# A change to a kernel

A Trainium2 kernel in raw Bass. Each change is traced through the code before it is run; then its result is given, and at the end why.

## The inputs

From the reference program:

~~~python
kernel_name = 'mk_adj_resnorm_d4_adj_r2_62e921'
~~~

The reference program's inputs, by name, type and shape:

~~~text
x: float32 [64, 128, 128]
adj: float32 [64, 128, 128]
L0_gnn_Wq: float32 [128, 128]
L0_gnn_Wk: float32 [128, 128]
L0_gnn_Wv: float32 [128, 128]
L1_gnn_W_l: float32 [128, 128]
L1_gnn_W_r: float32 [128, 128]
L1_gnn_w_attn: float32 [16]
L2_gnn_W1: float32 [256, 128]
L2_gnn_b1: float32 [128]
L2_gnn_W2: float32 [128, 128]
L2_gnn_b2: float32 [128]
L2_gnn_gamma: float32 [128]
L2_gnn_beta: float32 [128]
L3_gnn_weight: float32 [128, 128]
L3_gnn_bias: float32 [128]
~~~

## The kernel

This version passes the check below. Parts that the changes do not touch are left out, as marked.

~~~python
from contextlib import ExitStack
import concourse.bass as bass
from concourse import mybir
F32 = mybir.dt.float32
ALU = mybir.AluOpType
ACT = mybir.ActivationFunctionType
AX = mybir.AxisListType
P = 128
B = 64
HEADS = 8
HF = P // HEADS
SLOPE = 0.2
# ... lines 13 to 19 left out
TILES = 10
ECAP = TILES * P
CHUNK = 512
CHUNKS = -(-ECAP // CHUNK)
Q = 4
# ... lines 25 to 31 left out
class Steps:
    def __init__(self, eng, sem, base=0):
        self.eng, self.sem, self.base, self.n = eng, sem, base, 0
    def add(self, instruction):
        instruction.then_inc(self.sem, 1)
        self.n += 1
    def wait(self):
        self.eng.wait_ge(self.sem, self.base + self.n)
def layer0(nc, e):
    c = ExitStack()
    with c:
        def sb(name, shape, dt=F32):
            return c.enter_context(nc.sbuf_tensor("a_" + name, shape, dt))
        def sem(name):
            return c.enter_context(nc.semaphore("a_" + name))
        cur, ident = e.cur, e.ident
        xin = sb("xin", [P, 2, G, P])
# ... lines 49 to 56 left out
        top = sb("top", [P, 2, G])
# ... lines 58 to 62 left out
        res = sb("res", [P, G, P])
# ... lines 64 to 66 left out
        xT_mm, xT_ok, t_mm, t_ok, xv_mm, xv_ok, s_mm = (sem(k) for k in (
            "xT_mm", "xT_ok", "t_mm", "t_ok", "xv_mm", "xv_ok", "s_mm"))
        top_ok, ex_ok, pr_ok, prT_mm, prT_ok, o_mm, cen_ok, sq_ok = (sem(k) for k in (
            "top_ok", "ex_ok", "pr_ok", "prT_mm", "prT_ok", "o_mm", "cen_ok", "sq_ok"))
        res_ok, seq_f, seq_b = sem("res_ok"), sem("seq_f"), sem("seq_b")
# ... lines 72 to 84 left out
        with nc.Block() as block:
# ... lines 86 to 97 left out
            def _(pe):
                def front(n, b):
# ... lines 100 to 104 left out
                    m.then_inc(xT_mm, 1)
# ... lines 106 to 119 left out
                def back(n, b):
# ... lines 121 to 128 left out
                    if not (isinstance(n, int) and n == 0):
                        pe.wait_ge(res_ok, n)
                    for g in range(G):
                        m = pe.matmul(bO[:, P * g:P * g + P], prT[:, b, g, :], xv[:, b, g, :], start=True, stop=True)
                    m.then_inc(o_mm, 1)
                pipeline(pe, front, back)
            @block.scalar
            def _(act):
                def front(n, b):
                    act.wait_ge(xT_mm, n + 1)
                    if not isinstance(n, int) or n >= 2:
                        act.wait_ge(s_mm, n - 1)
                    act.copy(xT[:, b, :, :], grp(bX)).then_inc(xT_ok, 1)
                    act.wait_ge(xv_mm, n + 1)
                    if not isinstance(n, int) or n >= 2:
                        act.wait_ge(o_mm, n - 1)
                    act.copy(xv[:, b, :, :], grp(bV)).then_inc(xv_ok, 1)
# ... lines 146 to 151 left out
                def back(n, b):
                    act.wait_ge(prT_mm, n + 1)
                    act.copy(prT[:, b, :, :], grp(bP)).then_inc(prT_ok, 1)
                    act.wait_ge(cen_ok, n + 1)
                    for g in range(G):
# ... lines 157 to 160 left out
                        act.activation(junk[:, :], cur[:, n * G + g, :], ACT.Square,
                                       accum_out=e.sqsum[:, bass.ds(n * G + g, 1)]).then_inc(sq_ok, 1)
                pipeline(act, front, back)
            @block.vector
            def _(v):
                def front(n, b):
# ... lines 167 to 179 left out
                    v.tensor_reduce(top[:, b, :], sm[:, b, :, :], AX.X, ALU.max, negate=True).then_inc(top_ok, 1)
# ... lines 181 to 186 left out
                def back(n, b):
# ... lines 188 to 197 left out
                    v.wait_ge(o_mm, n + 1)
                    v.tensor_tensor(res[:, :, :], grp(bO), xin[:, b, :, :], ALU.add).then_inc(res_ok, 1)
                    v.wait_ge(res_ok, n + 1)
# ... lines 201 to 204 left out
                    v.tensor_tensor(cur[:, bass.ds(n * G, G), :], res[:, :, :],
                                    mean[:, :].unsqueeze(2).broadcast_to([P, G, P]), ALU.subtract).then_inc(cen_ok, 1)
# ... lines 207 to 211 left out
        def sem(name):
            return c.enter_context(nc.semaphore("p_" + name))
# ... lines 214 to 247 left out
def packed_buffers(nc, c, tag, slots):
# ... lines 249 to 251 left out
    def sem(name):
        return c.enter_context(nc.semaphore(tag + name))
# ... lines 254 to 257 left out
    s.after = sb("after", [P, ECAP])
    s.SI = sb("SI", [P, 2, ECAP], F32R)
    s.SJ = sb("SJ", [P, slots, ECAP], F32R)
    s.SIT = sb("SIT", [P, slots, TILES, P])
    s.xin = sb("xin", [P, 2, P])
    s.xT = sb("xT", [P, P])
    s.hi = sb("hi", [P, 2, 2 * P], F32R)
    s.lo = sb("lo", [P, 2, 2 * P], F32R)
    s.junk = sb("junk", [P, P])
    s.mean = sb("mean", [P, Q])
    s.res = sb("res", [P, Q, P])
    s.a_in = [sem(f"a_in{b}") for b in range(2)]
    s.x_seq = sem("x_seq")
    s.x_ok = sem("x_ok")
    s.seq_p = sem("seq_p")
    s.c_ok = sem("c_ok")
    s.si_ok = sem("si_ok")
    s.c_mm = sem("c_mm")
    s.sj_ok = sem("sj_ok")
    s.s_mm = sem("s_mm")
    s.sit_ok = sem("sit_ok")
    s.xT_mm = sem("xT_mm")
# ... lines 280 to 291 left out
def tiles(k):
    return range(4 * k, min(4 * k + 4, TILES))
def every_step(eng, step, extra):
    for pos in range(8):
        step(0, pos, False)
    with eng.Fori(1, B // 8 - 1) as K:
        for pos in range(8):
            step(K, pos, True)
    for n in range(B - 8, B + extra):
        step(n // 8, n % 8, False)
def load_adjacency(sp, e, s):
    for n in range(2):
        sp.dma_start(s.ain[:, n, :], e.adj_v[:, n, :]).then_inc(s.a_in[n], 16)
    with sp.Fori(1, B // 2) as k:
        for b in range(2):
            sp.wait_ge(s.c_ok, 2 * k + b - 1)
            sp.dma_start(s.ain[:, b, :], e.adj_v[:, 2 * k + b, :]).then_inc(s.a_in[b], 16)
# ... lines 309 to 319 stand in the diff
    first, end = e.first[:, bass.ds(n, 1)], e.end[:, bass.ds(n, 1)]
    v.wait_ge(s.a_in[b], 16 * (4 * K + pos // 2) + 16)
    q.add(v.tensor_tensor_scan(s.number[:, :], e.ones[:, :], s.ain[:, b, :], first, ALU.mult, ALU.add))
    if late:
        v.wait_ge(s.c_mm, 3 * n - 3)
    q.wait()
    v.tensor_tensor(s.C[:, b, :], s.number[:, :], s.ain[:, b, :], ALU.mult).then_inc(s.c_ok, 1)
    q.add(v.tensor_scalar(s.after[:, :], e.number1[:, :], first, None, ALU.is_gt))
    if late:
        for sem in si_users:
            v.wait_ge(sem, 3 * n - 3)
    q.wait()
    v.scalar_tensor_tensor(s.SI[:, b, :], e.number1[:, :], end, s.after[:, :], ALU.is_le, ALU.mult).then_inc(s.si_ok, 1)
def split_low(v, s, ring, K, pos, late, hi_count):
    n = 8 * K + pos
    v.wait_ge(s.hi_ok, hi_count * n + hi_count)
    if late:
# ... lines 337 to 347 left out
def transpose_rows(pe, e, s, bank, pos, k):
    for j in tiles(k):
        m = pe.transpose(bank[:, P * (j - 4 * k):P * (j - 4 * k) + P], s.SI[:, pos % 2, P * j:P * j + P].bitcast(F32),
                         e.ident[:, :])
    m.then_inc(s.s_mm, 1)
def evacuate_rows(act, s, ring, K, pos):
    n = 8 * K + pos
    for k in range(CHUNKS):
        act.wait_ge(s.s_mm, 3 * n + k + 1)
        act.copy(s.SIT[:, pos % s.slots, tiles(k).start:tiles(k).stop, :],
                 ring[k][:, 0:width(k)].rearrange("p (j i) -> p j i", i=P)).then_inc(s.sit_ok, 1)
def gather_pairs(pe, s, bank, pos, k):
    w, cs, b = width(k), chunk(k), pos % 2
    pe.matmul(bank[:, 0:w], s.hi[:, b, 0:P], s.SJ[:, pos % s.slots, cs], start=True, stop=False)
    pe.matmul(bank[:, 0:w], s.lo[:, b, 0:P], s.SJ[:, pos % s.slots, cs], start=False, stop=False)
    pe.matmul(bank[:, 0:w], s.hi[:, b, P:2 * P], s.SI[:, b, cs], start=False, stop=False)
    pe.matmul(bank[:, 0:w], s.lo[:, b, P:2 * P], s.SI[:, b, cs], start=False, stop=True).then_inc(s.u_mm, 1)
def centre(v, e, s, z, i):
    z.add(v.tensor_reduce(s.mean[:, :], s.res[:, :, :], AX.X, ALU.add))
    z.wait()
    z.add(v.tensor_scalar(s.mean[:, :], s.mean[:, :], 1.0 / P, None, ALU.mult))
    z.wait()
    v.tensor_tensor(e.cur[:, bass.ds(Q * i, Q), :], s.res[:, :, :], s.mean[:, :].unsqueeze(2).broadcast_to([P, Q, P]),
                    ALU.subtract).then_inc(s.cen_ok, 1)
def squares(act, e, s, i):
    act.wait_ge(s.cen_ok, i + 1)
    for q in range(Q):
        act.wait_ge(s.sq_ok, Q * i + q + 1)
        act.activation(s.junk[:, :], e.cur[:, Q * i + q, :], ACT.Square,
                       accum_out=e.sqsum[:, bass.ds(Q * i + q, 1)]).then_inc(s.sq_ok, 1)
def layer1_packed(nc, e):
    c = ExitStack()
    with c:
        def sb(name, shape, dt=F32):
            return c.enter_context(nc.sbuf_tensor("b_" + name, shape, dt))
        def sem(name):
            return c.enter_context(nc.semaphore("b_" + name))
        LAG = 5
        W = P + HEADS
        H = Q * HEADS
# ... lines 388 to 394 left out
        top = sb("top", [H, ECAP])
        aT = sb("aT", [P, 2, TILES, H])
        wt = sb("wt", [P, 2, TILES, W])
# ... lines 398 to 408 left out
        at_ok = sem("at_ok")
        g_mm = sem("g_mm")
        w_ok = sem("w_ok")
        wa_ok = sem("wa_ok")
        o_mm = sem("o_mm")
        os_ok = sem("os_ok")
        seq_c = sem("seq_c")
        ring = e.banks[0:3]
        bU = e.banks[3:5]
# ... lines 418 to 420 left out
        def prepared(n, inner):
            return inner or n + 1 < B
        def summed(n, inner):
            return inner or LAG <= n < B + LAG
        def softened(n, pos, inner):
            return pos % Q == 0 and (inner or Q <= n <= B)
        def finished(n, pos, inner):
            return pos % Q == 1 and (inner or n >= Q + LAG)
        def batches(K, pos):
            return 8 // Q * K + pos // Q
        def softmaxes(K, pos):
            return 8 // Q * K + (pos - LAG) // Q + 1
        def parity(pos):
            return ((pos - LAG) // Q) % 2
        with nc.Block() as block:
            @block.sync
            def _(sp):
                load_adjacency(sp, e, s)
            @block.gpsimd
            def _(pool):
                pool.memset(s.junk[:, :], 0.0).then_inc(s.sq_ok, 1)
                pool.memset(mark[:, 0:1], 0.0).then_inc(pad_ok, 1)
                pool.memset(mark[:, ECAP:ECAP + 1], 0.0).then_inc(pad_ok, 1)
                normalise_x(pool, e, s, 0, 0, False)
                def step(K, pos, inner):
                    n = 8 * K + pos
                    m, b, q = n - LAG, (pos - LAG) % 2, (pos - LAG) % Q
                    if prepared(n, inner):
                        normalise_x(pool, e, s, K, pos + 1, inner or n >= 1)
                    if summed(n, inner):
# ... lines 451 to 457 stand in the diff
                pe.wait_ge(s.x_ok, 1)
                pe.transpose(ring[0][:, 0:P], s.xin[:, 0, :], e.ident[:, :]).then_inc(s.xT_mm, 1)
                pe.wait_ge(s.xT_ok, 1)
                pe.matmul(ring[1][:, 0:2 * P], s.xT[:, :], e.WlrT[:, :, :], start=True, stop=True).then_inc(s.p_mm, 1)
                def step(K, pos, inner):
                    n = 8 * K + pos
                    m, ms = n - LAG, (pos - LAG) % 8
                    A, N, S = scored(n, inner), prepared(n, inner), summed(n, inner)
                    if A:
# ... lines 467 to 469 left out
                        if inner or n > LAG:
# ... lines 471 to 474 left out
                        if inner or n > LAG:
# ... lines 476 to 482 left out
                    if N:
                        pe.wait_ge(s.x_ok, n + 2)
                        pe.wait_ge(s.sit_ok, 3 * n + 1)
                        pe.transpose(ring[0][:, 0:P], s.xin[:, (pos + 1) % 2, :], e.ident[:, :]).then_inc(s.xT_mm, 1)
# ... lines 487 to 516 left out
                    if A:
                        if pos % Q == 1 and (inner or n > Q):
                            pe.wait_ge(at_ok, batches(K, pos))
                        gather(0)
                        gather(1)
                    if S:
                        pe.wait_ge(w_ok, 3 * m + 3)
                        pe.wait_ge(wa_ok, m + 1)
                        for j in range(TILES):
                            d = pe.matmul(ring[2][:, 0:W], s.SIT[:, ms, j, :], wt[:, (pos - LAG) % 2, j, :],
                                          start=(j == 0), stop=(j == TILES - 1))
                        d.then_inc(o_mm, 1)
# ... lines 529 to 535 left out
                    if softened(n, pos, inner):
                        i = batches(K, pos)
                        pe.wait_ge(ex_ok, i)
                        if A:
# ... lines 540 to 547 stand in the diff
            def _(act):
                def project(K, pos, late, reuse):
                    n = 8 * K + pos
                    act.wait_ge(s.xT_mm, n + 1)
                    act.copy(s.xT[:, :], ring[0][:, 0:P]).then_inc(s.xT_ok, 1)
                    act.wait_ge(s.p_mm, n + 1)
                    if late:
                        act.wait_ge(s.u_mm, 3 * n - 3)
                    act.copy(s.hi[:, pos % 2, :], ring[1][:, 0:2 * P]).then_inc(s.hi_ok, 1)
                    if reuse:
                        act.wait_ge(g_mm, 3 * n - 21)
                    act.copy(grs[:, pos % 8, :], ring[1][:, P:2 * P]).then_inc(s.hi_ok, 1)
                project(0, 0, False, False)
                def step(K, pos, inner):
                    n = 8 * K + pos
                    m = n - LAG
                    i = batches(K, pos)
                    if softened(n, pos, inner):
                        act.wait_ge(e_mm, 3 * n)
                        if inner or n > Q:
                            act.wait_ge(z_ok, i - 1)
                        act.copy(es[:, :], bE[0:2 * H, 0:ECAP]).then_inc(es_ok, 1)
                    if scored(n, inner):
                        if inner or n >= 8:
                            act.wait_ge(o_mm, n - 7)
                        evacuate_rows(act, s, ring, K, pos)
                    if prepared(n, inner):
                        project(K, pos + 1, inner or n + 1 >= 2, inner or n + 1 >= 8)
                    if scored(n, inner):
                        for k in range(CHUNKS):
                            act.wait_ge(s.u_mm, 3 * n + k + 1)
                            if inner or 3 * n + k >= 2:
                                act.wait_ge(v_ok, 3 * n + k - 1)
                            b = (pos + k) % 2
                            act.mul(t[:, b, 0:width(k)], bU[b][:, 0:width(k)], SLOPE).then_inc(t_ok, 1)
                    if summed(n, inner):
                        act.wait_ge(o_mm, m + 1)
                        if (pos - LAG) % Q == 0 and (inner or m >= Q):
                            act.wait_ge(s.cen_ok, i - 1)
                        act.copy(os[:, (pos - LAG) % Q, :], ring[2][:, 0:W]).then_inc(os_ok, 1)
                    if softened(n, pos, inner):
                        act.wait_ge(z_ok, i)
                        act.activation(top[:, :], top[:, :], ACT.Exp).then_inc(ex_ok, 1)
                        for h in range(2):
                            act.wait_ge(at_mm, 2 * i - 1 + h)
                            d = act.copy(aT[:, (pos // Q + 1) % 2, TILES // 2 * h:TILES // 2 * (h + 1), :],
                                         bU[(pos + CHUNKS + h) % 2][:, 0:TILES // 2 * H].rearrange("p (j c) -> p j c", c=H))
                        d.then_inc(at_ok, 1)
                    if finished(n, pos, inner):
                        squares(act, e, s, i - 2)
                every_step(act, step, LAG + 2)
            @block.vector
            def _(v):
                prepare_edges(v, e, s, 0, 0, False, ())
                split_low(v, s, ring, 0, 0, False, 2)
                def step(K, pos, inner):
# ... lines 604 to 610 left out
                    if prepared(n, inner):
                        prepare_edges(v, e, s, K, pos + 1, inner or n + 1 >= 2, (s.s_mm, e_mm))
                    if summed(n, inner):
                        v.wait_ge(at_ok, softmaxes(K, pos))
                        if inner or m >= 2:
                            v.wait_ge(o_mm, m - 1)
                        for k in range(CHUNKS):
                            r = len(tiles(k))
                            v.wait_ge(g_mm, 3 * m + k + 1)
                            att = aT[:, parity(pos), 4 * k:4 * k + r, HEADS * q:HEADS * (q + 1)]
                            v.tensor_tensor(wt[:, b, 4 * k:4 * k + r, 0:P].rearrange("p r (h f) -> p r h f", h=HEADS),
                                            ring[(k + 1) % 3][:, 0:P * r].rearrange("p (r h f) -> p r h f", r=r, h=HEADS),
                                            att.unsqueeze(3).broadcast_to([P, r, HEADS, HF]), ALU.mult).then_inc(w_ok, 1)
                    if finished(n, pos, inner):
                        z = Steps(v, seq_c, 6 * (i - 2))
                        v.wait_ge(os_ok, n - LAG)
                        z.add(v.reciprocal(rden[:, :, :], os[:, :, P:W]))
                        z.wait()
                        z.add(v.tensor_tensor(s.res[:, :, :].rearrange("p q (h f) -> p q h f", h=HEADS),
                                              os[:, :, 0:P].rearrange("p q (h f) -> p q h f", h=HEADS),
                                              rden[:, :, :].unsqueeze(3).broadcast_to([P, Q, HEADS, HF]), ALU.mult))
                        z.wait()
                        z.add(v.scalar_tensor_tensor(s.res[:, :, :], s.res[:, :, :], SLOPE, s.res[:, :, :], ALU.mult, ALU.max))
                        z.wait()
                        z.add(v.tensor_tensor(s.res[:, :, :], s.res[:, :, :], e.cur[:, bass.ds(Q * (i - 2), Q), :], ALU.add))
                        z.wait()
                        centre(v, e, s, z, i - 2)
                    if prepared(n, inner):
                        split_low(v, s, ring, K, pos + 1, inner or n + 1 >= 2, 2)
                    if scored(n, inner):
                        for k in range(CHUNKS):
                            v.wait_ge(t_ok, 3 * n + k + 1)
# ... lines 643 to 645 left out
                            v.tensor_tensor(vv[:, b, 0:w], bU[b][:, 0:w], t[:, b, 0:w], ALU.max).then_inc(v_ok, 1)
                    if softened(n, pos, inner):
                        z = Steps(v, seq_z, 3 * (i - 1))
                        v.wait_ge(es_ok, i)
                        v.wait_ge(pad_ok, 2)
                        z.add(v.tensor_tensor(mark[:, 1:ECAP], es[H:2 * H, 1:ECAP], es[H:2 * H, 0:ECAP - 1], ALU.subtract))
                        z.wait()
                        z.add(v.tensor_tensor_scan(run[:, :], mark[:, 0:ECAP], es[0:H, :], LOWEST, ALU.add, ALU.max))
# ... lines 654 to 659 left out
                        v.tensor_tensor(top[:, :], es[0:H, :], top[:, :], ALU.subtract).then_inc(z_ok, 1)
                every_step(v, step, LAG + 2)
def layer2_packed(nc, e):
    c = ExitStack()
    with c:
        def sb(name, shape, dt=F32):
            return c.enter_context(nc.sbuf_tensor("c_" + name, shape, dt))
        def sem(name):
            return c.enter_context(nc.semaphore("c_" + name))
# ... lines 669 to 672 left out
        z = sb("z", [P, 2, TILES, P])
# ... lines 674 to 678 left out
        root_ok = sem("root_ok")
        inv_ok = sem("inv_ok")
        z_ok = sem("z_ok")
        o_mm = sem("o_mm")
        o_read = sem("o_read")
        seq_c = sem("seq_c")
        res_ok = sem("res_ok")
        ring = e.banks[0:3]
        bU = e.banks[3:5]
        bY = e.banks[5:7]
        bO = e.banks[7]
        def gathered(n, inner):
            return inner or n < B
        def prepared(n, inner):
            return inner or n + 1 < B
        def summed(n, inner):
            return inner or 1 <= n <= B
# ... lines 696 to 699 left out
        with nc.Block() as block:
            @block.sync
            def _(sp):
                load_adjacency(sp, e, s)
            @block.gpsimd
            def _(pool):
                pool.memset(s.junk[:, :], 0.0).then_inc(s.sq_ok, 1)
                normalise_x(pool, e, s, 0, 0, False)
                def step(K, pos, inner):
                    n = 8 * K + pos
                    if prepared(n, inner):
                        normalise_x(pool, e, s, K, pos + 1, inner or n >= 1)
                every_step(pool, step, 0)
            @block.tensor
            def _(pe):
                pe.wait_ge(s.x_ok, 1)
                pe.transpose(ring[0][:, 0:P], s.xin[:, 0, :], e.ident[:, :]).then_inc(s.xT_mm, 1)
                pe.wait_ge(s.xT_ok, 1)
                pe.matmul(ring[1][:, 0:2 * P], s.xT[:, :], e.W1s[:, :, :], start=True, stop=True).then_inc(s.p_mm, 1)
                def step(K, pos, inner):
                    n = 8 * K + pos
                    A, N, S = gathered(n, inner), prepared(n, inner), summed(n, inner)
# ... lines 722 to 734 left out
                    if N:
                        pe.wait_ge(s.x_ok, n + 2)
                        pe.wait_ge(s.sit_ok, 3 * n + 1)
                        pe.transpose(ring[0][:, 0:P], s.xin[:, (pos + 1) % 2, :], e.ident[:, :]).then_inc(s.xT_mm, 1)
# ... lines 739 to 755 left out
                    if S:
# ... lines 757 to 764 left out
                        d.then_inc(o_mm, 1)
# ... lines 766 to 774 left out
                every_step(pe, step, 2)
            @block.scalar
            def _(act):
                def project(K, pos, late):
                    n = 8 * K + pos
                    act.wait_ge(s.xT_mm, n + 1)
                    act.copy(s.xT[:, :], ring[0][:, 0:P]).then_inc(s.xT_ok, 1)
                    act.wait_ge(s.p_mm, n + 1)
                    if late:
                        act.wait_ge(s.u_mm, 3 * n - 3)
                    act.copy(s.hi[:, pos % 2, :], ring[1][:, 0:2 * P]).then_inc(s.hi_ok, 1)
                project(0, 0, False)
                def step(K, pos, inner):
                    n = 8 * K + pos
                    def rectify(k):
                        b = (pos + k) % 2
                        act.wait_ge(s.u_mm, 3 * n + k + 1)
                        if inner or 3 * n + k >= 2:
                            act.wait_ge(y_mm, 3 * n + k - 1)
                        act.activation(h[:, b, 0:width(k)], bU[b][:, 0:width(k)], ACT.Relu,
                                       bias=e.b1c[:, 0:1]).then_inc(h_ok, 1)
                    def square(k):
                        b = (pos + k) % 2
                        act.wait_ge(y_mm, 3 * n + k + 1)
                        if inner or 3 * n + k >= 2:
                            act.wait_ge(sum_ok, 3 * n + k - 1)
                        act.activation(ysq[:, b, 0:width(k)], bY[b][:, 0:width(k)], ACT.Square).then_inc(ysq_ok, 1)
                    def root(k):
                        r = len(tiles(k))
                        act.wait_ge(sum_ok, 3 * n + k + 1)
                        sd = var[:, (pos + k) % 2, 0:r]
                        act.activation(sd, sd, ACT.Sqrt, bias=e.eps[:, 0:1], scale=1.0 / P).then_inc(root_ok, 1)
                    if gathered(n, inner):
                        if inner or n >= 2:
                            act.wait_ge(o_mm, n - 1)
                        evacuate_rows(act, s, ring, K, pos)
                        rectify(0)
                        rectify(1)
                    if prepared(n, inner):
                        project(K, pos + 1, inner or n + 1 >= 2)
                    if gathered(n, inner):
                        square(0)
                        rectify(2)
                        square(1)
                        root(0)
                        square(2)
                        root(1)
                        root(2)
                    if finished(n, pos, inner):
                        squares(act, e, s, batches(K, pos) - 1)
                every_step(act, step, 2)
            @block.vector
            def _(v):
                prepare_edges(v, e, s, 0, 0, False, ())
                split_low(v, s, ring, 0, 0, False, 1)
                def step(K, pos, inner):
# ... lines 831 to 838 left out
                    def scale(k):
# ... lines 840 to 843 left out
                        v.tensor_tensor(z[:, pos % 2, 4 * k:4 * k + r, :], bY[b][:, 0:width(k)].rearrange("p (j f) -> p j f", f=P),
                                        var[:, b, 0:r].unsqueeze(2).broadcast_to([P, r, P]), ALU.mult).then_inc(z_ok, 1)
                    if gathered(n, inner):
                        if inner or n >= 2:
                            v.wait_ge(s.u_mm, 3 * n - 3)
                        number_edges(v, e, s, ring, K, pos)
                    if prepared(n, inner):
                        prepare_edges(v, e, s, K, pos + 1, inner or n + 1 >= 2, (s.s_mm, s.u_mm))
                    if finished(n, pos, inner):
                        i = batches(K, pos) - 1
                        q = Steps(v, seq_c, 4 * i)
                        v.wait_ge(o_mm, n - 1)
                        v.tensor_tensor(s.res[:, :, :], bO[:, :].rearrange("p (q f) -> p q f", f=P),
                                        e.gam[:, :].unsqueeze(1).broadcast_to([P, Q, P]), ALU.mult).then_inc(o_read, 1)
                        q.add(v.tensor_tensor(bb[:, :, :], e.bet[:, :].unsqueeze(1).broadcast_to([P, Q, P]),
                                              e.deg[:, 0, bass.ds(Q * i, Q)].unsqueeze(2).broadcast_to([P, Q, P]), ALU.mult))
                        q.wait()
                        v.wait_ge(o_read, i + 1)
                        q.add(v.tensor_tensor(s.res[:, :, :], s.res[:, :, :], bb[:, :, :], ALU.add))
                        q.wait()
                        v.tensor_tensor(s.res[:, :, :], s.res[:, :, :], e.cur[:, bass.ds(Q * i, Q), :], ALU.add).then_inc(res_ok, 1)
                        v.wait_ge(res_ok, i + 1)
                        centre(v, e, s, q, i)
                    if prepared(n, inner):
                        split_low(v, s, ring, K, pos + 1, inner or n + 1 >= 2, 1)
                    if gathered(n, inner):
                        if inner or n >= 2:
                            v.wait_ge(o_mm, n - 1)
                        total(0)
                        total(1)
                        scale(0)
                        total(2)
                        scale(1)
                        scale(2)
                every_step(v, step, 2)
class Masks:
    pass
def dense_masks(nc, c, e):
# ... lines 882 to 893 left out
    with nc.Block() as block:
        @block.gpsimd
        def _(pool):
# ... lines 897 to 900 left out
            pool.affine_select(out=m.Rep[:, :, :], in_=m.Rep[:, :, :], compare_op=ALU.not_equal, fill=1.0,
                               base=0, pattern=[[-1, P], [0, HEADS]], channel_multiplier=1).then_inc(masks, 1)
            pool.affine_select(out=m.RepT[:, :, :], in_=m.RepT[:, :, :], compare_op=ALU.is_ge, fill=0.0,
                               base=0, pattern=[[P, NRT], [-HEADS, P]], channel_multiplier=1).then_inc(masks, 1)
            pool.wait_ge(masks, 5)
            pool.affine_select(out=m.RepT[:, :, :], in_=m.RepT[:, :, :], compare_op=ALU.is_ge, fill=0.0,
                               base=HEADS - 1, pattern=[[-P, NRT], [HEADS, P]], channel_multiplier=-1).then_inc(masks, 1)
        @block.tensor
        def _(pe):
            pe.transpose(banks[1][0:HEADS, 0:P], e.hsel[:, :], e.ident[:, :]).then_inc(heads_mm, 1)
# ... lines 911 to 913 left out
        def _(v):
            v.wait_ge(masks, 3)
            v.tensor_scalar(m.Wpad[:, P - HEADS:P], e.hsel[:, :], e.wcol[:, 0:1], None, ALU.mult)
            v.tensor_copy(rep8[:, :].rearrange("k (r h) -> k r h", h=HEADS),
                          e.ident[0:HEADS, 0:HEADS].unsqueeze(1).broadcast_to([HEADS, RT, HEADS])).then_inc(made, 1)
            v.wait_ge(heads_mm, 1)
            v.tensor_copy(hselT[:, :], banks[1][0:HEADS, 0:P]).then_inc(made, 1)
# ... lines 921 to 924 left out
def layer1_dense(nc, e):
    c = ExitStack()
    with c:
        def sb(name, shape, dt=F32):
            return c.enter_context(nc.sbuf_tensor("gb_" + name, shape, dt))
        def sem(name):
            return c.enter_context(nc.semaphore("gb_" + name))
        cur, ident = e.cur, e.ident
        ain = sb("ain", [P, P])
        xin = sb("xin", [P, P])
# ... lines 935 to 942 left out
        top = sb("top", [P, 1])
        ex = sb("ex", [P, P])
        den = sb("den", [P, 1])
        aT = sb("aT", [P, P])
        od = sb("od", [P, P])
        res = sb("res", [P, P])
        mean = sb("mean", [P, 1])
        junk = sb("junk", [P, P])
        (a_in, x_ok, xT_mm, xT_ok, g_mm, gT_ok, lk_ok, lk_used, e_mm, rep_mm, arep_ok, top_ok, ex_ok, a_ok, aT_mm, aT_ok,
         o_mm, od_ok, out_mm, cen_ok, sq_ok, seq_g, seq_s, seq_t) = (sem(k) for k in (
# ... lines 953 to 958 left out
        with nc.Block() as block:
# ... lines 960 to 966 left out
            def _(pe):
                with pe.Fori(0, B) as n:
                    pe.wait_ge(x_ok, n + 1)
                    pe.transpose(bX[:, 0:P], xin[:, :], ident[:, :]).then_inc(xT_mm, 1)
# ... lines 971 to 976 left out
                    for t in range(NRT):
# ... lines 978 to 989 left out
                        pe.transpose(bT[:, 0:P], ex[:, :], ident[:, :]).then_inc(aT_mm, 1)
                        pe.wait_ge(aT_ok, m + 1)
                        pe.matmul(bO[:, 0:P], aT[:, :], gr[:, :], start=True, stop=True).then_inc(o_mm, 1)
# ... lines 993 to 995 left out
            def _(act):
                with act.Fori(0, B) as n:
                    act.wait_ge(xT_mm, n + 1)
                    act.copy(xT[:, :], bX[:, 0:P]).then_inc(xT_ok, 1)
                    act.wait_ge(g_mm, n + 1)
                    act.copy(gT[:, :, :], bG[:, 0:2 * P].rearrange("p (a f) -> p a f", a=2)).then_inc(gT_ok, 1)
                    act.copy(gr[:, :], bG[:, 2 * P:3 * P]).then_inc(seq_g, 1)
                    act.wait_ge(seq_g, n + 1)
                    for t in range(NRT):
                        m = NRT * n + t
                        act.wait_ge(top_ok, m + 1)
                        act.activation(ex[:, :], sc[:, :], ACT.Exp, bias=top[:, 0:1], accum_out=den[:, 0:1]).then_inc(ex_ok, 1)
                        act.wait_ge(aT_mm, m + 1)
                        act.copy(aT[:, :], bT[:, 0:P]).then_inc(aT_ok, 1)
                    act.wait_ge(cen_ok, n + 1)
                    act.activation(junk[:, :], cur[:, n, :], ACT.Square, accum_out=e.sqsum[:, bass.ds(n, 1)]).then_inc(sq_ok, 1)
                    act.wait_ge(sq_ok, n + 1)
            @block.vector
            def _(v):
                with v.Fori(0, B) as n:
                    v.tensor_copy(xin[:, :], cur[:, n, :]).then_inc(x_ok, 1)
                    v.wait_ge(gT_ok, n + 1)
                    v.wait_ge(seq_g, n + 1)
                    for t in range(NRT):
                        m = NRT * n + t
                        for k in range(RT // RS):
# ... lines 1022 to 1033 left out
                            v.scalar_tensor_tensor(lk[:, b, :, :], u[:, b, :, :], SLOPE, u[:, b, :, :],
                                                   ALU.mult, ALU.max).then_inc(lk_ok, 1)
# ... lines 1036 to 1066 left out
def layer2_dense(nc, e):
    c = ExitStack()
    with c:
        def sb(name, shape, dt=F32):
            return c.enter_context(nc.sbuf_tensor("gc_" + name, shape, dt))
        def sem(name):
            return c.enter_context(nc.semaphore("gc_" + name))
        cur, ident = e.cur, e.ident
        ain = sb("ain", [P, P])
        aT = sb("aT", [P, P])
        xin = sb("xin", [P, P])
# ... lines 1078 to 1086 left out
        res = sb("res", [P, P])
# ... lines 1088 to 1196 left out
def layer3(nc, e):
    c = ExitStack()
    with c:
        def sb(name, shape, dt=F32):
            return c.enter_context(nc.sbuf_tensor("d_" + name, shape, dt))
        def sem(name):
            return c.enter_context(nc.semaphore("d_" + name))
        cur, ident = e.cur, e.ident
# ... lines 1205 to 1208 left out
        aT = sb("aT", [P, 2, G, P])
        gT = sb("gT", [P, 2, G, P])
        res = sb("res", [P, G, P])
# ... lines 1212 to 1214 left out
        self_ok, sum_ok, root_ok, xd_ok, aT_mm, aT_ok, g_mm, g_ok, o_mm, res_ok, cen_ok, sq_ok, seq_f, seq_b = (
# ... lines 1216 to 1230 left out
        with nc.Block() as block:
            @block.sync
            def _(sp):
                def load(n, b):
                    sp.dma_start(ain[:, b, :, :], e.adj_v[:, bass.ds(n * G, G), :]).then_inc(a_in[b], 16)
# ... lines 1236 to 1243 left out
            def _(pe):
# ... lines 1245 to 1258 left out
                def back(n, b):
                    pe.wait_ge(g_ok, n + 1)
                    if not (isinstance(n, int) and n == 0):
                        pe.wait_ge(res_ok, n)
                    for g in range(G):
                        m = pe.matmul(bO[:, P * g:P * g + P], gT[:, b, g, :], e.W3[:, :], start=True, stop=True)
                    m.then_inc(o_mm, 1)
                pipeline(pe, front, back)
            @block.scalar
            def _(act):
                def front(n, b):
# ... lines 1270 to 1274 left out
                    act.copy(aT[:, b, :, :], grp(bA)).then_inc(aT_ok, 1)
                    act.wait_ge(g_mm, n + 1)
                    if not isinstance(n, int) or n >= 2:
                        act.wait_ge(o_mm, n - 1)
                    act.copy(gT[:, b, :, :], grp(bG)).then_inc(g_ok, 1)
                def back(n, b):
                    act.wait_ge(cen_ok, n + 1)
                    for g in range(G):
                        if not (isinstance(n, int) and n == 0 and g == 0):
                            act.wait_ge(sq_ok, G * n + g)
                        act.activation(junk[:, :], cur[:, n * G + g, :], ACT.Square,
                                       accum_out=e.sqsum[:, bass.ds(n * G + g, 1)]).then_inc(sq_ok, 1)
                pipeline(act, front, back)
            @block.vector
            def _(v):
                def front(n, b):
                    q = Steps(v, seq_f, 5 * n)
                    v.wait_ge(a_in[b], 8 * (n - b) + 16)
                    v.tensor_tensor(ain[:, b, :, :], ain[:, b, :, :],
                                    ident[:, :].unsqueeze(1).broadcast_to([P, G, P]), ALU.add).then_inc(self_ok, 1)
# ... lines 1295 to 1308 left out
                    v.tensor_tensor(xd[:, b, :, :], cur[:, bass.ds(n * G, G), :],
                                    dg[:, b, :].unsqueeze(2).broadcast_to([P, G, P]), ALU.mult).then_inc(xd_ok, 1)
                def back(n, b):
                    q = Steps(v, seq_b, 4 * n)
                    v.wait_ge(o_mm, n + 1)
# ... lines 1314 to 1316 left out
                    v.tensor_tensor(res[:, :, :], res[:, :, :], cur[:, bass.ds(n * G, G), :], ALU.add).then_inc(res_ok, 1)
                    v.wait_ge(res_ok, n + 1)
# ... lines 1319 to 1325 left out
                    v.tensor_tensor(cur[:, bass.ds(n * G, G), :], res[:, :, :],
                                    mean[:, :].unsqueeze(2).broadcast_to([P, G, P]), ALU.subtract).then_inc(cen_ok, 1)
                    v.wait_ge(cen_ok, n + 1)
                pipeline(v, front, back)
def roots(nc, e, tag):
    c = ExitStack()
    with c:
        root_ok, rstd_ok = (c.enter_context(nc.semaphore(tag + k)) for k in ("root_ok", "rstd_ok"))
        with nc.Block() as block:
            @block.scalar
            def _(act):
                act.activation(e.rstd[:, :], e.sqsum[:, :], ACT.Sqrt, bias=e.eps[:, 0:1],
                               scale=1.0 / P).then_inc(root_ok, 1)
            @block.vector
            def _(v):
                v.wait_ge(root_ok, 1)
                v.reciprocal(e.rstd[:, :], e.rstd[:, :]).then_inc(rstd_ok, 1)
# ... lines 1343 to 1352 left out
def normalise(nc, e, tag, last=False):
    c = ExitStack()
    with c:
        root_ok, rstd_ok, scaled, stored = (c.enter_context(nc.semaphore(tag + k)) for k in (
            "root_ok", "rstd_ok", "scaled", "stored"))
        with nc.Block() as block:
            @block.scalar
            def _(act):
                act.activation(e.rstd[:, :], e.sqsum[:, :], ACT.Sqrt, bias=e.eps[:, 0:1],
                               scale=1.0 / P).then_inc(root_ok, 1)
            @block.vector
            def _(v):
                v.wait_ge(root_ok, 1)
                v.reciprocal(e.rstd[:, :], e.rstd[:, :]).then_inc(rstd_ok, 1)
                v.wait_ge(rstd_ok, 1)
                with v.Fori(0, NG) as n:
                    part = e.cur[:, bass.ds(n * G, G), :]
                    v.tensor_tensor(part, part, e.rstd[:, bass.ds(n * G, G)].unsqueeze(2).broadcast_to([P, G, P]),
                                    ALU.mult).then_inc(scaled, 1)
            @block.tensor
            def _(pe):
                pe.wait_ge(rstd_ok, 1)
            @block.gpsimd
            def _(pool):
                pool.wait_ge(rstd_ok, 1)
            @block.sync
            def _(sp):
                sp.wait_ge(rstd_ok, 1)
                if last:
                    with sp.Fori(0, NG) as n:
                        sp.wait_ge(scaled, n + 1)
# ... lines 1384 to 1390 stand in the diff
            return ctx.enter_context(nc.sbuf_tensor(name, shape, dt))
        def pb(name, shape, dt=F32):
            return ctx.enter_context(nc.psum_tensor(name, shape, dt))
        def sem(name):
            return ctx.enter_context(nc.semaphore(name))
# ... lines 1396 to 1398 left out
        cur = sb("cur", [P, B, P])
        sqsum = sb("sqsum", [P, B])
        rstd = sb("rstd", [P, B])
        eps = sb("eps", [P, 1])
        ident = sb("ident", [P, P])
# ... lines 1404 to 1425 left out
        general = sb("general", [P, 1], I32)
# ... lines 1427 to 1429 left out
        with ExitStack() as c0:
# ... lines 1431 to 1443 left out
            with nc.Block() as block:
                @block.sync
                def _(sp):
# ... lines 1447 to 1451 left out
                    sp.dma_start(W3[:, :], weight).then_inc(weights_in, 16)
# ... lines 1453 to 1460 left out
                def _(pool):
# ... lines 1462 to 1474 left out
                    pool.affine_select(out=hsel[:, :], in_=hsel[:, :], compare_op=ALU.is_ge, fill=0.0,
                                       base=0, pattern=[[-HF, HEADS]], channel_multiplier=1).then_inc(masks, 1)
                    pool.wait_ge(masks, 11)
                    pool.affine_select(out=hsel[:, :], in_=hsel[:, :], compare_op=ALU.is_ge, fill=0.0,
                                       base=HF - 1, pattern=[[HF, HEADS]], channel_multiplier=-1).then_inc(masks, 1)
                @block.tensor
                def _(pe):
# ... lines 1482 to 1486 left out
                    pe.transpose(banks[0][:, 3 * P:4 * P], raw[:, 4, :], ident[:, :]).then_inc(w_ready, 1)
                @block.vector
                def _(v):
# ... lines 1490 to 1503 left out
                    H = Q * HEADS
# ... lines 1505 to 1534 left out
        e.cur = cur
        e.sqsum = sqsum
        e.rstd = rstd
        e.eps = eps
        e.ident = ident
# ... lines 1540 to 1561 left out
        e.general = general
        e.wide = wide
        e.banks = banks
        e.x_v = x_v
        e.adj_v = adj_v
# ... lines 1567 to 1603 stand in the diff
_OUTS = [((B, P, P), 'float32')]
def kernel(**inputs):
    import numpy as _np
# ... lines 1607 to 1622 left out
~~~

## The check

Each version is built for the chip and then run in the instruction-level simulator with its race detector on. The run must end, and the outputs must be finite and agree with the reference within bounds. A version can fail by a data race, a semaphore race, a deadlock, NaN or inf, wrong values, a read of memory that it has not written, or a refusal by the build. The simulator fills memory that was never written with NaN and refuses most reads of bytes that still belong to an earlier tile. The race detector takes semaphore waits and drains, with what follows from them, as order. Queue order serves between TensorE's matmuls and transposes, except in the row-tile case below; on another engine it does not order a compute instruction's write after an earlier compute instruction's read, whatever the distance. It also counts as data races, when nothing orders them, two engines on one PSUM bank and 32-partition quadrant, reads included; two matmuls from different row tiles of one tiling mode into one bank and quadrant; and two Pool instructions in which different Q7 cores both read or both write the same 16 partitions, the cores being counted from each operand's start partition. A wait on an engine's compute instruction covers its earlier compute instructions. Most reads of SBUF or PSUM bytes last written under another tensor's name are refused, padding included.

## Change 1, to the kernel above

~~~diff
--- before.py
+++ after.py
@@ -309,11 +309,12 @@
 def normalise_x(pool, e, s, K, pos, late):
     n = 8 * K + pos
     part = e.cur[:, bass.ds(n, 1), :].rearrange("p a f -> p (a f)")
-    pool.tensor_tensor(part, part, e.rstd[:, bass.ds(n, 1)].broadcast_to([P, P]), ALU.mult).then_inc(s.x_seq, 1)
-    pool.wait_ge(s.x_seq, n + 1)
+    rstd = e.rstd[:, bass.ds(n, 1)].broadcast_to([P, P])
     if late:
         pool.wait_ge(s.xT_mm, n - 1)
-    pool.tensor_copy(s.xin[:, pos % 2, :], part).then_inc(s.x_ok, 1)
+    pool.tensor_tensor(s.xin[:, pos % 2, :], part, rstd, ALU.mult).then_inc(s.x_ok, 1)
+    pool.wait_ge(s.x_ok, n + 1)
+    pool.tensor_tensor(part, part, rstd, ALU.mult).then_inc(s.x_seq, 1)
 def prepare_edges(v, e, s, K, pos, late, si_users):
     n, b = 8 * K + pos, pos % 2
     q = Steps(v, s.seq_p, 2 * n)
@@ -451,7 +452,7 @@
                         pool.wait_ge(at_ok, softmaxes(K, pos))
                         if inner or m >= 2:
                             pool.wait_ge(o_mm, m - 1)
-                        pool.tensor_copy(wt[:, b, :, P:W], aT[:, parity(pos), :, HEADS * q:HEADS * (q + 1)]).then_inc(wa_ok, 1)
+                        pool.tensor_scalar(wt[:, b, :, P:W], aT[:, parity(pos), :, HEADS * q:HEADS * (q + 1)], 1.0, None, ALU.mult).then_inc(wa_ok, 1)
                 every_step(pool, step, LAG + 2)
             @block.tensor
             def _(pe):
@@ -540,8 +541,9 @@
                             pe.wait_ge(v_ok, 3 * n + 3)
                         for h in range(2):
                             for j in range(TILES // 2):
-                                d = pe.transpose(bU[(pos + CHUNKS + h) % 2][:, H * j:H * j + H],
-                                                 top[:, P * (TILES // 2 * h + j):P * (TILES // 2 * h + j) + P], e.ident[0:H, 0:H])
+                                d = pe.matmul(bU[(pos + CHUNKS + h) % 2][:, H * j:H * j + H],
+                                              top[:, P * (TILES // 2 * h + j):P * (TILES // 2 * h + j) + P],
+                                              e.ident[0:H, 0:H], start=True, stop=True)
                             d.then_inc(at_mm, 1)
                 every_step(pe, step, LAG + 2)
             @block.scalar
@@ -1384,7 +1386,7 @@
                         sp.dma_start(e.out_v[:, bass.ds(n * G, G), :], e.cur[:, bass.ds(n * G, G), :]).then_inc(stored, 16)
                     sp.wait_ge(stored, 16 * NG)
 def adjacency_stack(nc, x, adj, Wq, Wk, Wv, W_l, W_r, w_attn, W1, b1, W2, b2, gamma, beta,
-                    weight, bias, out, mode=None, tag=3):
+                    weight, bias, out):
     ctx = ExitStack()
     with ctx:
         def sb(name, shape, dt=F32):
@@ -1567,37 +1569,28 @@
         e.out_v = out_v
         layer0(nc, e)
         prepare(nc, e)
-        if mode is None:
-            flag = nc.values_load(general[0:1, 0:1], min_val=0, max_val=1)
-            before = nc.snapshot_sems()
-            with nc.If(flag > 0):
-                middle_general(nc, e)
-            nc.restore_sems(before)
-            with nc.Else():
-                middle_packed(nc, e)
-            nc.end_ifs()
-        elif mode:
+        flag = nc.values_load(general[0:1, 0:1], min_val=0, max_val=1)
+        before = nc.snapshot_sems()
+        with nc.If(flag > 0):
             middle_general(nc, e)
-        else:
-            middle_packed(nc, e, tag)
-        if tag == 3:
-            layer3(nc, e)
-            normalise(nc, e, "d_", last=True)
+        nc.restore_sems(before)
+        with nc.Else():
+            middle_packed(nc, e)
+        nc.end_ifs()
+        layer3(nc, e)
+        normalise(nc, e, "d_", last=True)
 def middle_general(nc, e):
     normalise(nc, e, "na_")
     layer1_dense(nc, e)
     normalise(nc, e, "nb_")
     layer2_dense(nc, e)
     normalise(nc, e, "nc_")
-def middle_packed(nc, e, tag=3):
+def middle_packed(nc, e):
     roots(nc, e, "ra_")
     layer1_packed(nc, e)
-    if tag == 1:
-        normalise(nc, e, "d_", last=True)
-        return
     roots(nc, e, "rb_")
     layer2_packed(nc, e)
-    normalise(nc, e, "nd_", last=(tag == 2))
+    normalise(nc, e, "nd_")
 _INS = ['x', 'adj', 'L0_gnn_Wq', 'L0_gnn_Wk', 'L0_gnn_Wv', 'L1_gnn_W_l', 'L1_gnn_W_r', 'L1_gnn_w_attn',
         'L2_gnn_W1', 'L2_gnn_b1', 'L2_gnn_W2', 'L2_gnn_b2', 'L2_gnn_gamma', 'L2_gnn_beta',
         'L3_gnn_weight', 'L3_gnn_bias']
~~~

### Trace

1. The diff, hunk by hunk.
   - `normalise_x`: the product now goes into `s.xin[:, pos % 2, :]` first (`x_ok`). After a self-wait on `x_ok`, `part` in `e.cur` is scaled in place (`x_seq`). The wait on `x_seq` is gone.
   - layer1 Pool step: `tensor_copy` into `wt[:, b, :, P:W]` becomes `tensor_scalar` by 1.0, with the same `wa_ok`.
   - layer1 PE: ten `pe.transpose` into the `bU` banks become `pe.matmul` against `e.ident[0:H, 0:H]`, with the same `at_mm`.
   - `adjacency_stack` and `middle_packed`: the `mode` and `tag` arguments and their branches are removed.

2. `normalise_x`, within Pool. Graph 0: the first product reads cur[0] and rstd[0] and writes xin[0], giving x_ok = 1. `pool.wait_ge(s.x_ok, n + 1)` waits for 1, then cur[0] is rewritten and x_seq = 1. The in-place write follows the read of `part` by that wait. Every increment on `x_ok` is made by Pool, each followed by its own wait, so no ambiguous count arises. The value in xin is the same product as before.

3. Reuse of xin. Graph 2 writes xin[0]. `late` is true (the caller passes `inner or n >= 1` with n = 1), and the wait is xT_mm >= 1, which is the transpose of graph 0. Graph 63 writes xin[1] after xT_mm >= 62, the transpose of graph 61, which used slot 1. Graph 1 is not late, but slot 1 is fresh. PE reads xin for graph n+1 after `pe.wait_ge(s.x_ok, n + 2)`, whose increment is now on the product itself. This part closes.

4. Who else reads `e.cur`? The Vector engine adds the residual from `e.cur[:, bass.ds(Q * i, Q), :]`, and `centre` overwrites the same columns. Formerly x_ok = n+1 followed the in-place scaling of graph n. Now the scaling of graph n comes after x_ok = n+1, so a waiter on that count no longer covers it. It is covered only by x_ok = n+2 or by a later Pool increment. No printed line outside `normalise_x` waits on `x_seq`, and the one wait that existed is removed.

5. Layer 1. The first finish is n = 9: i = 2, graphs 0..3, and by then x_ok is far past 5. The last finish is n = 69: K = 8, pos = 5, i = 17, graphs 60..63. Is the scaling of graph 63 ordered before it? Pool makes that scaling in step 62 and then, in the same step, issues the `wa_ok` instruction for m = 57. PE takes `pe.wait_ge(wa_ok, m + 1)` before its `o_mm`. Activation waits for `o_mm` and increments `os_ok`, and Vector takes `v.wait_ge(os_ok, n - LAG)` = 64. The wait on the `wa_ok` instruction covers Pool's earlier instructions. Layer 1 closes.

6. Layer 2. The Pool step there holds only `normalise_x(pool, e, s, K, pos + 1, inner or n >= 1)`, under `prepared`. There is no `wa_ok`. The definition of `finished` is left out, but `v.wait_ge(o_mm, n - 1)` and `i = batches(K, pos) - 1` fit a finish one step after a batch is summed: n = 5 for graphs 0..3 (o_mm 4), n = 61 for graphs 56..59 (o_mm 60), and n = 65 for graphs 60..63 (o_mm 64).
   - Middle batch, n = 61: the scaling of graph 59 precedes Pool's x_ok = 61. PE waits for x_ok 61 in step 59, ahead of the matmuls that bring o_mm to 60. Covered.
   - Last batch, n = 65: graph 63 is prepared in step 62. Pool writes xin (x_ok = 64), waits for 64, and scales cur[63] (x_seq = 64). That is Pool's last instruction in the block, since `prepared` is false at n = 63 and `every_step(pool, step, 0)` ends there.

7. Does any chain reach Vector from that last scaling? PE's greatest x_ok wait is 64, in step 62 (`n + 2`), and x_ok = 64 is incremented by the instruction before the scaling. Vector's printed waits ahead of the read are o_mm 64, o_read 16 and its own steps. o_mm 64 descends from PE, whose knowledge of Pool ends at x_ok = 64. The waits on `s.sit_ok`, `s.hi_ok`, `y_mm` and `u_mm` come from engines that learn nothing later of Pool. The block end joins the engines only afterwards. So `v.tensor_tensor(s.res..., e.cur[:, bass.ds(Q * i, Q), :], ALU.add)` at i = 15 reads cur[63] with Pool's write unordered, and the `centre` write to cur[60..63] is unordered against it too. In time Pool most likely finishes long before, but the Trainium skill says the engines are independent and synchronise only through semaphores. A hidden wait on `x_seq` in the left-out PE or Vector lines would close this; none is printed, and the old order did not need one.

8. Pool `tensor_scalar`. The fp32 input `[P, 10, 8]` is strided from aT, the output has the same shape, and both are in SBUF. Multiplying by 1.0 keeps the values. The neighbouring waits on `at_ok` and `o_mm` are unchanged. Both operands start at partition 0, so each Q7 core keeps its own partitions. Closed.

9. The matmuls. H = Q * HEADS = 32. The stationary operand is `top[:, 128 columns]` (K = 32, M = 128) and the moving operand is ident[0:32, 0:32] (N = 32). The output is 128 x 32 at columns H*j up to 160, within one 512-column bank. `lhsT.T @ rhs` gives top transposed, the same values. Five `start=True` groups share a bank, but each is complete in one matmul. By the Trainium skill's PSUM page `first_mm` clears bits, not data, so the four earlier outputs survive. The next user, `gather_pairs`, opens with `start=True`. The exponentials were taken of es minus a running maximum; the lines that complete `top` are left out and unaltered. Order on the banks is unchanged. Closed.

10. Arguments. With the defaults `mode=None, tag=3`, the old path is exactly the new straight-line path: both branches built, then layer3 and the final normalise. The call inside `kernel` is left out, and the diff leaves it alone. `normalise(nc, e, "nd_")` uses `last=False`, as `last=(tag == 2)` did with the default `tag=3`. The packed branch runs when `general` is 0. The lines that set it are left out, and the general branch would avoid layer 2 packed. The d4 in the kernel name suggests sparse adjacency, hence the packed branch.

11. Weighing. The transposes, the copy and the arguments hold. The fault is at the tail of layer 2: Pool's in-place scaling of cur[63] carries only `x_seq`, on which no printed line waits, while Vector reads and rewrites those bytes in the last batch. It is missing order on every schedule of the packed path, so the forecast is a data race. The remaining doubt lies in unseen waits and in which branch runs.

Verdict before the run: it fails with a data race (chance of passing: 24 in 100).

### Result

The version failed with a data race.

~~~text
RaceCondition: Single-core race (core 0)
READ(cur) without proper synchronization with prior op WRITE(cur) which is Pool instruction #345, but this READ is only synchronized with Pool instructions through #344.
Prior Instruction I-8191 :  PL TensorTensor wait:S[c_x_ok]>=64 out=[dt.float32@cur_set+8064:[[8192, 128], [1, 128]]] in=[dt.float32@cur_set+8064:[[8192, 128], [1, 128]], dt.float32@rstd_set+63:[[64, 128], [0, 128]]] op=AluOpType.mult  update:S[c_x_seq]++1
Current Instruction I-12718 : DVE TensorTensor wait:S[c_seq_c]>=62 out=[dt.float32@c_res_set:[[512, 128], [1, 512]]] in=[dt.float32@c_res_set:[[512, 128], [1, 512]], dt.float32@cur_set+7680:[[8192, 128], [1, 512]]] op=AluOpType.add  update:S[c_res_ok]++1
~~~

## Trying a fix

Step 7 found this fault. The Pool write at `cur_set+8064` scales graph 63, which belongs to Vector's read from `cur_set+7680` at i = 15. `c_x_ok>=64` covers only the product, #344; #345 needs Vector's wait on `x_seq`. Layer 1 has the `wa_ok` chain.

~~~diff
--- before.py
+++ after.py
@@ -862,4 +862,5 @@
                         q.wait()
                         v.wait_ge(o_read, i + 1)
+                        v.wait_ge(s.x_seq, Q * i + Q)
                         q.add(v.tensor_tensor(s.res[:, :, :], s.res[:, :, :], bb[:, :, :], ALU.add))
                         q.wait()
~~~

The wait counts the scalings of graphs 0 through Q * i + 3, so the residual read and the later `centre` write follow Pool's in-place writes; the last count is 64. Successive `x_seq` increments are ordered by Pool's `x_ok` self-waits, so extra increments are safe. Pool prepares these graphs before the finish without needing it, so a deadlock is unlikely. A fault in layer 3 could still be hidden. Chance of passing: 92 in 100.

The patched version passed the check.

The run confirms that the added `s.x_seq` wait orders the residual read; the patched version was not run on a chip. The patch cures the fault and keeps the change; the wait stands one add earlier than the read of `cur` needs, since the add of `bb` after it does not touch `cur`. "covers only the product, #344" is too narrow: the count covers Pool's instructions through #344. "needs Vector's wait" is too strong: PE could wait for `s.x_seq`, n + 2, beside its `s.x_ok` wait, and `o_mm` would carry that order to Vector; this form was not run.

## Why change 1 failed

By the check's rules, a wait on an engine's compute instruction covers that instruction and the engine's earlier compute instructions, not a later write. Before the change the scaling came first, was awaited on Pool, and preceded the copy that published the graph, so the same chain covered both.

The Trainium skill's page "Trainium Architecture — The Big Picture" calls unsynchronised concurrent access to the same memory a real hazard, so the order is missing on a chip too. No run shows whether Pool would ever be late enough there to spoil values.

The trace in hindsight. The forecast was right, by the right cause. Steps 6 and 7 decided it. The "only" in step 4 leaves out the scaling's own `x_seq` increment, which would cover it for a waiter and which the patch uses. Step 6 inferred `finished` in layer 2, whose body is left out; the `c_seq_c` count and the offset in the message confirm i = 15. Step 7 allowed for a hidden wait on `x_seq`; the message rules out one that orders this pair. Step 10 guessed the packed branch from the kernel's name; the `c_` names confirm that it ran. Steps 8 and 9 agree with the patched version, which keeps the Pool `tensor_scalar` and the matmuls and passed; no run tested those hunks alone.

To carry over. When a write is moved behind the increment that used to publish it, follow the last trip of each block: earlier trips may be covered by the next trip's increment, while the final one, where another engine uses its bytes, needs a chain from its own increment, from that of a later compute instruction of the same engine, as `wa_ok` gave in layer 1, or from a drain of that engine.
